# A change to a kernel

A Trainium2 kernel in raw Bass. Each change is traced through the code before it is run; then its result is given, and at the end why.

## The inputs

From the reference program:

~~~python
kernel_name = 'mk_adj_resnorm_d1_adj_r2_e5d22d'
_drawn_inputs = setup_inputs
def setup_inputs(seed: int=0):
    np.random.seed(seed)
    _w = jnp.asarray
    def _rec_inputs():
        import jax
        import jax.numpy as jnp
        _gk = jax.random.key(seed)
        x = 0.0002141 + 1 * jax.random.normal(jax.random.fold_in(_gk, 1), (128, 64, 384), jnp.float32)
        _a = jax.random.bernoulli(jax.random.fold_in(_gk, 2), 0.125, (128, 64, 64))
        _a = jnp.logical_or(_a, jnp.swapaxes(_a, -1, -2))
        _a = jnp.logical_or(_a, jnp.eye(64, dtype=bool))
        adj = _a.astype(jnp.int32)
        return (x, adj)
    x, adj = _rec_inputs()
    def _L0_gnn_setup():
        import jax, jax.numpy as jnp
        import numpy as np
        B, S, HID, DEP, DS, NTYPES = (8, 128, 384, 64, 384, 45)
        NEG = -1000000000.0
        key = jax.random.key(seed)
        ks = jax.random.split(key, 10)
        sc = lambda fan_in: 1.0 / np.sqrt(fan_in)
        return {'h': jax.random.normal(ks[0], (B, S, HID), dtype=jnp.float32), 'dep_type_matrix': jax.random.randint(ks[1], (B, S, S), 0, NTYPES), 'dep_emb_table': jax.random.normal(ks[2], (NTYPES, DEP), dtype=jnp.float32), 'W1_w': jax.random.normal(ks[3], (HID + DEP, DS), dtype=jnp.float32) * sc(HID + DEP), 'W1_b': jnp.zeros((DS,), dtype=jnp.float32), 'W2_w': jax.random.normal(ks[4], (HID + DEP, DS), dtype=jnp.float32) * sc(HID + DEP), 'W2_b': jnp.zeros((DS,), dtype=jnp.float32), 'gcn_w': jax.random.normal(ks[5], (HID, HID), dtype=jnp.float32) * sc(HID), 'gcn_b': jnp.zeros((HID,), dtype=jnp.float32), 'Wo_w': jax.random.normal(ks[6], (DS, HID), dtype=jnp.float32) * sc(DS), 'Wo_b': jnp.zeros((HID,), dtype=jnp.float32)}
    _L0_gnn_all = _L0_gnn_setup()
    _L0_gnn_in = {k: v for k, v in _L0_gnn_all.items() if k in ('dep_emb_table', 'W1_w', 'W1_b', 'W2_w', 'W2_b', 'gcn_w', 'gcn_b', 'Wo_w', 'Wo_b')}
    del _L0_gnn_all
    return {'x': x, 'adj': adj, 'L0_gnn_dep_emb_table': _L0_gnn_in['dep_emb_table'], 'L0_gnn_W1_w': _L0_gnn_in['W1_w'], 'L0_gnn_W1_b': _L0_gnn_in['W1_b'], 'L0_gnn_W2_w': _L0_gnn_in['W2_w'], 'L0_gnn_W2_b': _L0_gnn_in['W2_b'], 'L0_gnn_gcn_w': _L0_gnn_in['gcn_w'], 'L0_gnn_gcn_b': _L0_gnn_in['gcn_b'], 'L0_gnn_Wo_w': _L0_gnn_in['Wo_w'], 'L0_gnn_Wo_b': _L0_gnn_in['Wo_b']}
def setup_inputs(seed=0):
    import zlib
    import numpy as np
    out = dict(_drawn_inputs(seed))
    spreads = {'L0_gnn_W1_b': (0.0, 0.1),
     'L0_gnn_W2_b': (0.0, 0.1),
     'L0_gnn_gcn_b': (0.0, 0.1),
     'L0_gnn_Wo_b': (0.0, 0.1)}
    factors = {}
    for name, (base, spread) in spreads.items():
        noise = np.random.default_rng([zlib.crc32(name.encode()), seed]).standard_normal(out[name].shape)
        drawn = base * np.exp(spread * noise) if base else spread * noise
        out[name] = jnp.asarray(drawn.astype(out[name].dtype))
    for name, factor in factors.items():
        out[name] = (out[name] * factor).astype(out[name].dtype)
    return out
~~~

## The kernel

This version passes the check below. Parts that the changes do not touch are left out, as marked.

~~~python
from contextlib import ExitStack
import concourse.bass as bass
from concourse import mybir
F32 = mybir.dt.float32
F32R = mybir.dt.float32r
I32 = mybir.dt.int32
ALU = mybir.AluOpType
ACT = mybir.ActivationFunctionType
AX_X = mybir.AxisListType.X
AX_XY = mybir.AxisListType.XY
P = 128
NEG = 1.0e9
EPS = 1e-5
WARM_UP = 3
def gnn_layernorm_kernel(nc, x, x_t, adj, adj_t, edge, biases, w1_t, w2_t, gcn_w, wo_w, wo_b, out):
    HID, TOKENS = x_t.shape
    NODES = adj.shape[2]
    EDIM, NTYPES = edge.shape[0], edge.shape[1] - 2 * HID
    C = HID // P
    PAIRS = 4
    GT = PAIRS * P
    GROUPS = TOKENS // GT
    HALVES = PAIRS // 2
    HW = HID + 2
    MIX = PAIRS * NODES
    LAST = GROUPS - 1
# ... lines 27 to 36 left out
    with ExitStack() as ctx:
        def sb(name, shape, dt=F32):
            return ctx.enter_context(nc.sbuf_tensor(name, shape, dt))
        def sem(name):
            return ctx.enter_context(nc.semaphore(name))
# ... lines 42 to 71 left out
        srow = sb("srow", [P, PAIRS])
        rel = sb("rel", [P, PAIRS, NODES])
        nmax = sb("nmax", [P, PAIRS])
        prob = sb("prob", [P, PAIRS, NODES])
# ... lines 76 to 78 left out
        weights = sb("weights", [P, PAIRS, NODES])
        at_sb = sb("at_sb", [P, MIX])
        hs_sb = sb("hs_sb", [P, C, GT])
        hs_hi = sb("hs_hi", [P, C, GT], F32R)
# ... lines 83 to 94 left out
        general = sb("general", [1, 1], I32)
        kinds = sb("kinds", [P, NTYPES], I32)
        ones = sb("ones", [P, 1])
        c1_all = sb("c1_all", [P, C, NTYPES])
        c2_all = sb("c2_all", [P, C, NTYPES])
        c12_all = sb("c12_all", [P, C, NTYPES])
        u_all = sb("u_all", [P, C, NTYPES])
        r_all = sb("r_all", [P, C, NTYPES])
        k_all = sb("k_all", [P, NTYPES])
        xu_sb = sb("xu_sb", [P, NTYPES])
        xr_sb = sb("xr_sb", [P, NTYPES])
        onehot = sb("onehot", [P, NODES, NTYPES])
        pick_u = sb("pick_u", [P, NODES])
        pick_r = sb("pick_r", [P, P])
        edges = sb("edges", [P, NODES])
        banks = ctx.enter_context(nc.psum_tensor("banks", [P, 8, 512], F32))
        bank = [banks[:, i, :] for i in range(8)]
        PROJ_BANK = [bank[4], bank[2], bank[3]]
        MIX_BANK = ((6, 6, 4), (7, 7, 5))
        VALUE_BANK = bank[1:5]
        score = bank[0]
        M_BANK = bank[5:8]
        PROJ0_BANK = bank[5:8]
        PROJ1_BANK = [bank[5], bank[2], bank[3]]
        C_BANK = bank[3], bank[4]
        edge_loaded = [sem(f"edge_loaded{i}") for i in range(2)]
        emb_ready = sem("emb_ready")
        bias_loaded = sem("bias_loaded")
        w12_loaded = [sem(f"w12_loaded{c}") for c in range(C)]
        gcn_loaded = sem("gcn_loaded")
        wob_loaded = sem("wob_loaded")
        wo_loaded = sem("wo_loaded")
        xt0_loaded = sem("xt0_loaded")
        xt_loaded = [sem(f"xt_loaded{i}") for i in range(2)]
        x_loaded = [sem(f"x_loaded{i}") for i in range(2)]
        adj_loaded = [sem(f"adj_loaded{i}") for i in range(2)]
        stored = [sem(f"stored{i}") for i in range(2)]
        max_zero = sem("max_zero")
        adjmax = sem("adjmax")
        rowmax_ready = sem("rowmax_ready")
        rowmax_mm = sem("rowmax_mm")
        allmax_ready = sem("allmax_ready")
        general_ready = sem("general_ready")
        ident_zero = sem("ident_zero")
        ident_ready = sem("ident_ready")
        warm_zero = sem("warm_zero")
        ones_ready = sem("ones_ready")
# ... lines 142 to 160 left out
        proj_mm = sem("proj_mm")
        gt_ready = sem("gt_ready")
        score_mm = sem("score_mm")
        value_mm = sem("value_mm")
        hg_ready = sem("hg_ready")
        srow_ready = sem("srow_ready")
        masked = sem("masked")
        expd = sem("expd")
        normed = sem("normed")
        turn_mm = sem("turn_mm")
        at_ready = sem("at_ready")
        mix_begun = sem("mix_begun")
        mix_mm = sem("mix_mm")
        hsr = sem("hsr")
        hshi = sem("hshi")
        hslo = sem("hslo")
        out_mm = sem("out_mm")
        added = sem("added")
        statd = sem("statd")
        aggrd = sem("aggrd")
# ... lines 181 to 214 left out
        def is_general(eng):
            eng.wait_ge(general_ready, 1)
            return eng.value_load(general[0:1, 0:1], min_val=0, max_val=1) > 0
        def f32(ap):
            return ap.bitcast(F32)
        def out_bank(g, q):
            if static(g, LAST - 2) and HALVES <= q:
                return bank[q - 1]
            if static(g, LAST - 1):
                return bank[(3, 1, 2, 3)[q]]
            if static(g, LAST):
                return bank[q + 1]
            return bank[(5, 6, 7, 1)[q]]
        def column(g, q):
            return q + PAIRS * max(g - (LAST - 2), 0) if isinstance(g, int) else q
        def x_home(g, slot):
            if static(g, LAST):
                return xt_sb[:, 0].rearrange("p c t -> p (c t)").rearrange("p (q d) -> p q d", d=HID)
            return x_sb[:, slot]
        def y_home(g, slot):
            if static(g, LAST):
                return xt_sb[:, 1].rearrange("p c t -> p (c t)").rearrange("p (q d) -> p q d", d=HID)
            return y_sb[:, slot]
        def hs_home(g):
            return (xt_hi[:, 0], xt_lo[:, 0]) if static(g, LAST - 1) else (hs_hi, hs_lo)
        def run(eng, body):
            body(0, 0)
            body(1, 1)
            with eng.Fori(0, (GROUPS - 4) // 2) as i:
                body(2 * i + 2, 0)
                body(2 * i + 3, 1)
            body(LAST - 1, 0)
            body(LAST, 1)
        def static(g, n):
            return isinstance(g, int) and g == n
        def before(g, n):
            return not isinstance(g, int) or g < n
        def half(g, slot):
            return g // 2 if isinstance(g, int) else (g - slot) // 2
        STORES = [HALVES * (GROUPS // 2), HALVES * (GROUPS // 2 - 1) + PAIRS]
        block = ctx.enter_context(nc.Block())
        @block.sync
        def _(sp):
            def load_adj(g, slot):
                for e in range(2):
                    sp.dma_start(adj_sb[e * NODES:(e + 1) * NODES, slot], adj_rows[g][e]).then_inc(adj_loaded[slot], 16)
# ... lines 261 to 274 left out
            def body(g, par):
                if before(g, GROUPS - 2):
                    sp.wait_ge(score_mm, g + 1)
                    sp.wait_ge(xlo, g + 1)
                    sp.dma_start(xt_sb[:, par], xt_cols[g + 2]).then_inc(xt_loaded[par], 16)
                    sp.wait_ge(masked, 3 * (g + 1))
                    sp.wait_ge(adjmax, g + 1)
                    load_adj(g + 2, par)
                if not static(g, 0):
                    if before(g, LAST - 1):
                        sp.wait_ge(added, PAIRS * g)
                        sp.dma_start(x_sb[:, 1 - par], x_rows[g + 1]).then_inc(x_loaded[1 - par], 16)
                    elif static(g, LAST - 1):
                        sp.wait_ge(score_mm, g + 1)
                        sp.wait_ge(xlo, g + 1)
                        sp.dma_start(x_home(LAST, 1), x_rows[LAST]).then_inc(x_loaded[1], 16)
                    for h in range(HALVES):
                        qs = slice(2 * h, 2 * h + 2)
                        if static(g, LAST - 1) and h == 1:
                            continue
                        if static(g, LAST):
                            if h == 0:
                                sp.wait_ge(y_end, 1)
                                sp.dma_start(out_rows[g - 2][:, 2:4], y_sb[:, par, 2:4]).then_inc(stored[par], 16)
                            sp.wait_ge(y_end, h + 2)
                        else:
                            sp.wait_ge(y_ready, HALVES * (g - 1) + h + 1)
                        sp.dma_start(out_rows[g - 1][:, qs], y_sb[:, 1 - par, qs]).then_inc(stored[1 - par], 16)
            sp.dma_start(x_sb[:, 1], x_rows[1]).then_inc(x_loaded[1], 16)
            run(sp, body)
            for q in range(PAIRS):
                if q < PAIRS - 1:
                    sp.wait_ge(y_end, q + 4)
                else:
                    sp.wait_ge(y_ready, HALVES * (LAST - 1))
                sp.dma_start(out_rows[LAST][:, q], y_home(LAST, 1)[:, q]).then_inc(stored[1], 16)
# ... lines 311 to 321 left out
                    sp.wait_ge(pair_y_ready, n + 1)
                    sp.dma_start(out_pair[n], y_sb[:, 0, 0, :]).then_inc(pair_stored, 16)
                sp.wait_ge(pair_stored, 1 + 16 * (TOKENS // P))
        @block.tensor
        def _(pe):
            def three(acc, a_hi, a_lo, b_hi, b_lo, first, last):
                pe.matmul(acc, a_hi, b_hi, start=first, stop=False)
                pe.matmul(acc, a_hi, b_lo, start=False, stop=False)
                return pe.matmul(acc, a_lo, b_hi, start=False, stop=last)
            def proj(g, par, into=PROJ_BANK):
                if not (static(g, 0) or static(g, 1)):
                    pe.wait_ge(hg_ready, PAIRS * (g + 1))
                for f in range(C):
                    if static(g, 1) and 0 < f:
                        pe.wait_ge(hg_ready, PAIRS + f + 1)
                    fs = slice(f * P, (f + 1) * P)
                    for c in range(C):
                        mm = three(into[f][:, 0:GT], m_hi[:, c, fs], m_lo[:, c, fs],
                                   xt_hi[:, par, c, :], xt_lo[:, par, c, :], c == 0, c == C - 1)
                    mm.then_inc(proj_mm, 1)
            def score_stage(g, par):
                pe.wait_ge(gt_ready, C * (g + 1))
                for n in range(PAIRS):
                    for c in range(C):
                        for e in range(2):
                            q, h = HALVES * e + n // 2, n % 2
                            ts = slice(q * P + h * NODES, q * P + (h + 1) * NODES)
                            mm = pe.matmul(score[e * NODES:(e + 1) * NODES, n * NODES:(n + 1) * NODES],
                                           gt_sb[:, c, ts], xt_sb[:, par, c, ts], start=(c == 0), stop=(c == C - 1))
                mm.then_inc(score_mm, 1)
            def value(g, par, q):
                if static(g, 0):
                    if q == 0:
                        pe.wait_ge(xt0_lo, 1)
                    elif q == 2:
                        pe.wait_ge(xlo, 1)
                elif q == 0:
                    pe.wait_ge(xlo, g + 1)
                    if static(g, 1):
                        pe.wait_ge(hg_ready, PAIRS)
                    elif not static(g, 2):
                        pe.wait_ge(added, PAIRS * (g - 2))
                elif q == 3 and not static(g, 1):
                    pe.wait_ge(hshi, C * (g - 1))
                ts = slice(q * P, (q + 1) * P)
                for c in range(C):
                    if static(g, 0) and q == 0:
                        pe.wait_ge(gcn_lo_ready, C + c + 1)
                    mm = three(VALUE_BANK[q][:, 0:HW], xt_hi[:, par, c, ts], xt_lo[:, par, c, ts],
                               gcn_hi[:, c, :], gcn_lo[:, c, :], c == 0, c == C - 1)
                mm.then_inc(value_mm, 1)
            def turned(q):
                at = q % HALVES * P + q // HALVES * NODES
                return slice(at, at + NODES)
            def turn(g):
                pe.wait_ge(normed, 2 * (g + 1))
                for v in range(HALVES):
                    mm = pe.transpose(score[:, v * P:(v + 1) * P],
                                      weights[:, 2 * v:2 * v + 2, :].rearrange("p h n -> p (h n)"), ident[:])
                mm.then_inc(turn_mm, 1)
            def mix(g, par):
                pe.wait_ge(at_ready, g + 1)
                pe.wait_ge(hg_ready, PAIRS * (g + 1))
                if not static(g, LAST):
                    pe.wait_ge(gt_ready, C * (g + 1) + 1)
                    if not static(g, 0):
                        pe.wait_ge(added, PAIRS * (g - 1) + (2 if static(g, LAST - 1) else 3))
                pe.sem_inc(mix_begun, 1)
                def pass_of(*streams):
                    for q in range(PAIRS):
                        for f, h in streams:
                            at = MIX * (f % 2)
                            rows = slice(h * NODES, (h + 1) * NODES)
                            for e in range(2):
                                mm = pe.matmul(
                                    bank[MIX_BANK[h][f]][e * NODES:(e + 1) * NODES, at + q * NODES:at + (q + 1) * NODES],
                                    hg_sb[rows, par, q, f * P + e * NODES:f * P + (e + 1) * NODES],
                                    at_sb[rows, turned(q)], start=True, stop=True)
                    return mm
                pass_of((0, 1), (2, 0))
                pass_of((1, 1), (0, 0))
                pass_of((2, 1), (1, 0)).then_inc(mix_mm, 1)
            def out_high(g, q, c):
                ts = slice(q * P, (q + 1) * P)
                acc = out_bank(g, q)[:, 0:HID]
                pe.matmul(acc, hs_home(g)[0][:, c, ts], wo_hi[:, c, :], start=(c == 0), stop=False)
                pe.matmul(acc, hs_home(g)[0][:, c, ts], wo_lo[:, c, :], start=False, stop=False)
            def out_low(g, q, c):
                ts = slice(q * P, (q + 1) * P)
                mm = pe.matmul(out_bank(g, q)[:, 0:HID], hs_home(g)[1][:, c, ts], wo_hi[:, c, :],
                               start=False, stop=(c == C - 1))
                if c == C - 1:
                    mm.then_inc(out_mm, 1)
            def warm(n):
                for _ in range(n):
                    pe.matmul(VALUE_BANK[0][:, 0:HID], attn[:, 0, :], attn[:, 0:C, :].rearrange("p q n -> p (q n)"),
                              start=True, stop=True)
# ... lines 419 to 423 left out
            for c in range(C):
                for n, w, emb in ((0, w1e_sb, emb1_sb), (1, w2e_sb, emb2_sb)):
                    mm = pe.matmul(C_BANK[n][:, c:c + 1], w[:, c * P:(c + 1) * P], emb[:, 1:2], start=True, stop=True)
            mm.then_inc(c_mm, 1)
            for c in range(C):
                pe.wait_ge(w12_loaded[c], 32)
                if c == 0:
                    pe.wait_ge(c2_ready, 1)
                for d in range(C):
                    mm = pe.matmul(M_BANK[d][:, 0:HID + 1], w1t_sb[:, c, d * P:(d + 1) * P], w2t_sb[:, c, :],
                                   start=(c == 0), stop=(c == C - 1))
                    if c == C - 1:
                        mm.then_inc(m_mm, 1)
            def r_stage(d):
                for c in range(C):
                    pe.matmul(score[:, d:d + 1], w2t_sb[:, c, d * P:(d + 1) * P], c1_sb[:, c:c + 1],
                              start=(c == 0), stop=(c == C - 1))
            pe.wait_ge(c1_ready, 1)
            r_stage(0)
            r_stage(1)
            value(0, 0, 0)
            r_stage(2)
            pe.wait_ge(ones_ready, 1)
            pe.wait_ge(c12_sb_ready, 1)
            pe.matmul(score[:, C:2 * C], ones[:].to_broadcast([P, P]), c12_sb[:],
                      start=True, stop=True).then_inc(rk_mm, 1)
            value(0, 0, 1)
            pe.wait_ge(m_lo_ready, C)
            pe.wait_ge(xlo, 1)
            proj(0, 0, PROJ0_BANK)
            value(0, 0, 2)
            value(0, 0, 3)
            def out(g, qs):
                for q in qs:
                    if q == 0 and not static(g, LAST - 1):
                        pe.wait_ge(hslo, C * (g + 1))
                    if static(g, LAST - 2) and q == 2:
                        pe.wait_ge(hg_ready, PAIRS * LAST + 1)
                    elif static(g, LAST - 1) and 0 < q:
                        pe.wait_ge(added, PAIRS * (g - 1) + q + 2)
                    elif q == PAIRS - 1 and before(g, LAST - 2):
                        pe.wait_ge(hg_ready, PAIRS * (g + 2) + 1)
                    for c in range(C):
                        if static(g, LAST - 1) and q == 0:
                            pe.wait_ge(hshi, C * LAST if c == 0 else C * g + c + 1)
                        out_high(g, q, c)
                        if static(g, LAST - 1) and q == 0:
                            pe.wait_ge(hslo, C * g + c + 1)
                        out_low(g, q, c)
            def out_last(g):
                for c in range(C):
                    pe.wait_ge(hshi, C * g + c + 1)
                    for q in range(2):
                        if c == 0:
                            pe.wait_ge(added, PAIRS * (g - 1) + q + 2)
                        out_high(g, q, c)
                    pe.wait_ge(hslo, C * g + c + 1)
                    for q in range(2):
                        out_low(g, q, c)
                pe.wait_ge(added, PAIRS * g)
                for q in range(2, PAIRS):
                    for c in range(C):
                        out_high(g, q, c)
                        out_low(g, q, c)
            def body(g, par):
                if not static(g, 0):
                    mix(g - 1, 1 - par)
                score_stage(g, par)
                if static(g, LAST):
                    out(g - 2, (2, 3))
                    out(g - 1, (0, 1))
                    turn(g)
                    out(g - 1, (2,))
                    mix(g, par)
                    out(g - 1, (3,))
                    return
                for q in range(PAIRS):
                    value(g + 1, 1 - par, q)
                if static(g, 0):
                    pe.wait_ge(ident_ready, 1)
                else:
                    if static(g, 1):
                        pe.wait_ge(wo_lo_ready, 1)
                    out(g - 1, range(2 if static(g, LAST - 1) else PAIRS))
                turn(g)
                proj(g + 1, 1 - par, PROJ1_BANK if static(g, 0) else PROJ_BANK)
            run(pe, body)
            out_last(LAST)
            pe.wait_ge(rowmax_ready, 1)
            pe.wait_ge(at_ready, GROUPS)
            pe.transpose(score[0:1, 0:P], row_max[:], ident[:]).then_inc(rowmax_mm, 1)
            with pe.If(is_general(pe)):
                for slot in range(2):
                    pe.wait_ge(stored[slot], 1 + 16 * STORES[slot])
                for n, w, emb in ((0, w1e_sb, emb1_sb), (1, w2e_sb, emb2_sb)):
                    for c in range(C):
                        mm = pe.matmul(bank[1 + n][:, c * NTYPES:(c + 1) * NTYPES], w[:, c * P:(c + 1) * P], emb,
                                       start=True, stop=True)
                mm.then_inc(c_all_mm, 1)
                pe.wait_ge(c_all_ready, 1)
                pe.wait_ge(c12_ready, 1)
                for n, (w, c_all) in enumerate(((w1t_sb, c2_all), (w2t_sb, c1_all))):
                    for f in range(C):
                        for c in range(C):
                            pe.matmul(bank[3 + n][:, f * NTYPES:(f + 1) * NTYPES], w[:, c, f * P:(f + 1) * P],
                                      c_all[:, c, :], start=(c == 0), stop=(c == C - 1))
                for c in range(C):
                    mm = pe.matmul(bank[5][:, 0:NTYPES], ones[:].to_broadcast([P, P]), c12_all[:, c, :],
                                   start=(c == 0), stop=(c == C - 1))
                mm.then_inc(tables_mm, 1)
                pe.wait_ge(tables_ready, 1)
                with pe.Fori(0, TOKENS // P) as n:
# ... lines 536 to 542 left out
                    for acc, table in ((bank[2][:, 0:HID], gcn_sb), (bank[3][:, 0:NTYPES], u_all),
                                       (bank[4][:, 0:NTYPES], r_all)):
                        for c in range(C):
                            mm = pe.matmul(acc, xt_sb[:, 0, c, 0:P], table[:, c, :],
                                           start=(c == 0), stop=(c == C - 1))
                    mm.then_inc(pair_x_mm, 1)
                    pe.wait_ge(pair_x_ready, n + 1)
                    for c in range(C):
                        pe.matmul(score[:, 0:P], gt_sb[:, c, 0:P], xt_sb[:, 0, c, 0:P], start=(c == 0), stop=False)
                    pe.wait_ge(pair_pick, 6 * n + 3)
                    pe.matmul(score[:, 0:P], pick_r[:], ident[:], start=False, stop=True).then_inc(pair_score_mm, 1)
                    pe.wait_ge(pair_attn, n + 1)
                    pe.transpose(score[:, P:2 * P], attn[:, 0, :], ident[:]).then_inc(pair_turn_mm, 1)
                    pe.wait_ge(pair_at_ready, n + 1)
                    for f in range(C):
                        mm = pe.matmul(bank[5][:, f * P:(f + 1) * P], hg_sb[:, 0, 0, f * P:(f + 1) * P],
                                       at_sb[:, 0:P], start=True, stop=True)
                    mm.then_inc(pair_mix_mm, 1)
                    pe.wait_ge(pair_hs_ready, n + 1)
                    for c in range(C):
                        mm = pe.matmul(bank[6][:, 0:HID], hs_sb[:, c, 0:P], wo_sb[:, c, :],
                                       start=(c == 0), stop=(c == C - 1))
                    mm.then_inc(pair_out_mm, 1)
        @block.scalar
        def _(act):
# ... lines 568 to 572 left out
            def split_x(g, slot):
                act.wait_ge(xt_loaded[slot], 16 * (half(g, slot) + 1))
                act.copy(xt_hi[:, slot], xt_sb[:, slot]).then_inc(xhi, 1)
            def project_out(g, of=PROJ_BANK):
                for f in range(C):
                    act.wait_ge(proj_mm, C * g + f + 1)
                    act.activation(gt_sb[:, f, :], of[f][:, 0:GT], ACT.Identity,
                                   bias=r_sb[:, f:f + 1]).then_inc(gt_ready, 1)
            def row_terms(g, slot):
                act.wait_ge(hg_ready, PAIRS * (g + 1))
                for e in range(2):
                    for h in range(2):
                        at, of = slice(e * NODES, (e + 1) * NODES), slice(h * NODES, (h + 1) * NODES)
                        a = act.activation(srow[at, h:PAIRS:2], hg_sb[of, slot, HALVES * e:HALVES * (e + 1), HID], ACT.Identity,
                                           bias=k_sb[of, 0:1])
                a.then_inc(srow_ready, 1)
            def normalise_last(g, slot, n, pairs):
                act.wait_ge(nmr_ready, n)
                for q in pairs:
                    at = column(g, q)
                    a = act.activation(y_home(g, slot)[:, q, :], y_home(g, slot)[:, q, :], ACT.Identity,
                                       bias=nmr[:, at:at + 1], scale=rstd[:, at:at + 1])
                a.then_inc(y_end, 1)
            act.wait_ge(xt0_loaded, 16)
            act.copy(xt_hi[:, 0, :, 0:GT // 2], xt_sb[:, 0, :, 0:GT // 2]).then_inc(xt0_hi, 1)
            act.wait_ge(gcn_loaded, 16)
            for c in range(C):
                act.copy(gcn_hi[:, c, 0:HID], gcn_sb[:, c, :]).then_inc(gcn_hi_ready, 1)
            for d in range(C):
                act.wait_ge(m_mm, d + 1)
                act.copy(gcn_hi[:, d, HID:HW],
                         M_BANK[d][:, HID:HID + 1].to_broadcast([P, 2])).then_inc(gcn_hi_ready, 1)
            act.wait_ge(xt_loaded[0], 16)
            act.copy(xt_hi[:, 0, :, GT // 2:GT], xt_sb[:, 0, :, GT // 2:GT]).then_inc(xhi, 1)
            for d in range(C):
                act.wait_ge(gcn_lo_ready, C + d + 1)
                act.copy(m_hi[:, d, :], M_BANK[d][:, 0:HID]).then_inc(m_hi_ready, 1)
            split_x(1, 1)
            act.wait_ge(wo_loaded, 16)
            act.copy(wo_hi[:], wo_sb[:]).then_inc(wo_hi_ready, 1)
            act.wait_ge(rk_ready, 2)
            act.wait_ge(bias_loaded, 16)
            project_out(0, PROJ0_BANK)
            row_terms(0, 0)
            def mixed(f):
                at, b0, b1 = MIX * (f % 2), MIX_BANK[0][f], MIX_BANK[1][f]
                halves = banks[:, b0:b1 + 1, at:at + MIX]
                return halves.rearrange("p h (q n) -> p h q n", n=NODES)
            def by_graph(row):
                return row.rearrange("p (q h n) -> p h q n", h=2, n=NODES)
            def weigh(g):
                act.wait_ge(masked, 3 * (g + 1))
                for q in range(PAIRS):
                    a = act.activation(prob[:, q, :], rel[:, q, :], ACT.Exp, bias=nmax[:, q:q + 1],
                                       accum_out=psum_row[:, q:q + 1])
                a.then_inc(expd, 1)
            def hidden(g):
                act.wait_ge(mix_mm, g + 1)
                for f in range(C):
                    act.activation(by_graph(hs_sb[:, f, :]), mixed(f), ACT.Relu,
                                   bias=gb_sb[:, f:f + 1]).then_inc(hsr, 1)
                    act.activation(by_graph(hs_home(g)[0][:, f, :]), mixed(f), ACT.Relu,
                                   bias=gb_sb[:, f:f + 1]).then_inc(hshi, 1)
            def body(g, par):
                if not static(g, 0):
                    hidden(g - 1)
                weigh(g)
                if before(g, LAST - 1):
                    split_x(g + 2, par)
                if before(g, LAST):
                    row_terms(g + 1, 1 - par)
                act.wait_ge(turn_mm, g + 1)
                act.copy(at_sb[:], score[:, 0:MIX]).then_inc(at_ready, 1)
                if before(g, LAST):
                    project_out(g + 1, PROJ1_BANK if static(g, 0) else PROJ_BANK)
                else:
                    hidden(g)
            run(act, body)
            normalise_last(LAST - 2, 1, 1, (2, 3))
            normalise_last(LAST - 1, 0, 2, (0, 1))
            normalise_last(LAST - 1, 0, 3, (2, 3))
            for q in range(PAIRS - 1):
                normalise_last(LAST, 1, q + 4, (q,))
            with act.If(is_general(act)):
                with act.Fori(0, TOKENS // P) as n:
                    act.wait_ge(pair_rel, 5 * (n + 1))
                    act.activation(prob[:, 0, :], rel[:, 0, :], ACT.Exp, bias=nmax[:, 0:1],
                                   accum_out=psum_row[:, 0:1]).then_inc(pair_exp, 1)
                    act.wait_ge(pair_turn_mm, n + 1)
                    act.copy(at_sb[:, 0:P], score[:, P:2 * P]).then_inc(pair_at_ready, 1)
                    act.wait_ge(pair_mix_mm, n + 1)
                    for f in range(C):
                        a = act.activation(hs_sb[:, f, 0:P], bank[5][:, f * P:(f + 1) * P], ACT.Relu,
                                           bias=gb_sb[:, f:f + 1])
                    a.then_inc(pair_hs_ready, 1)
        @block.vector
        def _(dve):
            def value_out(g, slot, q):
                dve.wait_ge(value_mm, PAIRS * g + q + 1)
                dve.tensor_copy(hg_sb[:, slot, q, :], VALUE_BANK[q][:, 0:HID + 1]).then_inc(hg_ready, 1)
            def add_x(g, slot, q):
                if q == 0:
                    dve.wait_ge(xb, g + 1)
                    if not static(g, LAST):
                        dve.wait_ge(stored[slot], 1 + 16 * HALVES * half(g, slot))
                dve.wait_ge(out_mm, PAIRS * g + q + 1)
                dve.tensor_tensor(y_home(g, slot)[:, q, :], out_bank(g, q)[:, 0:HID], x_home(g, slot)[:, q, :],
                                  ALU.add).then_inc(added, 1)
            def statistics(g, slot, q):
                dve.wait_ge(added, PAIRS * g + q + 1)
                dve.bn_stats(stats[:, q, :], y_home(g, slot)[:, q, :]).then_inc(statd, 1)
            def residual(g, slot, q):
                add_x(g, slot, q)
                statistics(g, slot, q)
            def moments(g, pairs):
                for q in pairs:
                    a = dve.bn_aggr(mv[:, column(g, q), :], stats[:, q, :])
                a.then_inc(aggrd, 1)
            def normalise(g, slot, n, pairs):
                dve.wait_ge(rstd_ready, HALVES * g + n)
                for q in pairs:
                    at = column(g, q)
                    a = dve.tensor_scalar(y_home(g, slot)[:, q, :], y_home(g, slot)[:, q, :], mv[:, at, 0:1], rstd[:, at:at + 1],
                                          ALU.subtract, ALU.mult)
                a.then_inc(y_ready, 1)
# ... lines 698 to 730 left out
            value_out(0, 0, 1)
            dve.wait_ge(rk_mm, 1)
            dve.tensor_copy(r_sb[:], score[:, 0:C]).then_inc(rk_ready, 1)
            dve.tensor_reduce(k_sb[:], score[:, C:2 * C], AX_X, ALU.add).then_inc(rk_ready, 1)
            dve.wait_ge(wo_hi_ready, 1)
            dve.tensor_tensor(wo_lo[:], wo_sb[:], f32(wo_hi[:]), ALU.subtract).then_inc(wo_lo_ready, 1)
            for q in range(2, PAIRS):
                value_out(0, 0, q)
            def most(slot):
                dve.tensor_tensor(adj_max[:], adj_max[:], adj_sb[:, slot], ALU.max).then_inc(adjmax, 1)
            def low_half(g, chunks):
                for f in chunks:
                    dve.wait_ge(hsr, C * g + f + 1)
                    dve.wait_ge(hshi, C * g + f + 1)
                    dve.tensor_tensor(hs_home(g)[1][:, f, :], hs_sb[:, f, :], f32(hs_home(g)[0][:, f, :]),
                                      ALU.subtract).then_inc(hslo, 1)
            def body(g, par):
                dve.wait_ge(score_mm, g + 1)
                dve.wait_ge(negm, g + 1)
                dve.wait_ge(srow_ready, g + 1)
                for q in range(PAIRS):
                    a = dve.scalar_tensor_tensor(rel[:, q, :], score[:, q * NODES:(q + 1) * NODES],
                                                 srow[:, q:q + 1], adj_sb[:, par, q, :], ALU.add, ALU.mult)
                a.then_inc(masked, 1)
                dve.wait_ge(masked, 3 * g + 1)
                dve.tensor_tensor(rel[:], rel[:], neg_sb[:, par], ALU.add).then_inc(masked, 1)
                dve.wait_ge(masked, 3 * g + 2)
                dve.tensor_reduce(nmax[:], rel[:], AX_X, ALU.max, negate=True).then_inc(masked, 1)
                if static(g, LAST):
                    low_half(g - 1, range(C))
                    add_x(g - 2, par, 2)
                elif static(g, 0):
                    value_out(1, 1, 0)
                    value_out(1, 1, 1)
                else:
                    value_out(g + 1, 1 - par, 0)
                    low_half(g - 1, range(C))
                    value_out(g + 1, 1 - par, 1)
                dve.wait_ge(expd, g + 1)
                dve.reciprocal(rsum[:], psum_row[:]).then_inc(normed, 1)
                dve.wait_ge(normed, 2 * g + 1)
                dve.tensor_tensor(weights[:], prob[:], rsum[:].rearrange("p (q o) -> p q o", o=1)
                                  .to_broadcast([P, PAIRS, NODES]), ALU.mult).then_inc(normed, 1)
                if static(g, LAST):
# ... lines 775 to 793 left out
                    moments(g - 1, (2, 3))
                    return
                value_out(g + 1, 1 - par, 2)
                value_out(g + 1, 1 - par, 3)
                if static(g, 0):
                    dve.wait_ge(max_zero, 1)
                    most(par)
                    return
                whole = before(g, LAST - 1)
                residual(g - 1, 1 - par, 0)
# ... lines 804 to 811 left out
                most(par)
                moments(g - 1, (2, 3) if whole else (0, 1))
                normalise(g - 1, 1 - par, 1, (0, 1))
                if whole:
# ... lines 816 to 821 left out
            dve.wait_ge(rowmax_mm, 1)
            dve.tensor_reduce(all_max[:], score[0:1, 0:P], AX_X, ALU.max).then_inc(allmax_ready, 1)
            dve.wait_ge(allmax_ready, 1)
            dve.tensor_scalar(general[:], all_max[:], 1.0, None, ALU.is_gt).then_inc(general_ready, 1)
            normalise(LAST, 1, PAIRS, (PAIRS - 1,))
            with dve.If(is_general(dve)):
# ... lines 828 to 845 left out
                def spread(row):
                    return row.rearrange("p (o t) -> p o t", o=1).to_broadcast([P, NODES, NTYPES])
                with dve.Fori(0, TOKENS // P) as n:
                    dve.wait_ge(pair_x_mm, n + 1)
# ... lines 850 to 855 left out
                    for side, row in ((1, xr_sb), (0, xu_sb)):
                        done = 6 * n + (0 if side else 3)
                        if not side:
                            dve.wait_ge(pair_pick, done)
                        dve.tensor_tensor(onehot[:], adj_sb[:, side, 0, :].rearrange("p (m o) -> p m o", o=1)
# ... lines 861 to 866 left out
                        if side:
                            for h in range(2):
                                ps = slice(h * NODES, (h + 1) * NODES)
                                a = dve.tensor_reduce(pick_r[ps, ps], onehot[ps], AX_X, ALU.add)
                        else:
                            a = dve.tensor_reduce(pick_u[:], onehot[:], AX_X, ALU.add)
                        a.then_inc(pair_pick, 1)
                    dve.wait_ge(pair_score_mm, n + 1)
                    dve.wait_ge(pair_pick, 6 * (n + 1))
                    for h in range(2):
                        ps = slice(h * NODES, (h + 1) * NODES)
                        a = dve.tensor_tensor(rel[ps, 0, :], score[ps, ps], pick_u[ps], ALU.add)
                    a.then_inc(pair_rel, 1)
                    dve.tensor_scalar(edges[:], adj_sb[:, 0, 0, :], 0, None, ALU.not_equal).then_inc(pair_rel, 1)
                    dve.wait_ge(pair_rel, 5 * n + 2)
                    dve.tensor_scalar(neg_sb[:, 0, 0, :], edges[:], NEG, -NEG, ALU.mult, ALU.add)
                    dve.tensor_tensor(rel[:, 0, :], rel[:, 0, :], edges[:], ALU.mult).then_inc(pair_rel, 1)
                    dve.wait_ge(pair_rel, 5 * n + 3)
                    dve.tensor_tensor(rel[:, 0, :], rel[:, 0, :], neg_sb[:, 0, 0, :], ALU.add).then_inc(pair_rel, 1)
                    dve.wait_ge(pair_rel, 5 * n + 4)
                    dve.tensor_reduce(nmax[:, 0:1], rel[:, 0, :], AX_X, ALU.max, negate=True).then_inc(pair_rel, 1)
                    dve.wait_ge(pair_exp, n + 1)
                    dve.reciprocal(rsum[:, 0:1], psum_row[:, 0:1]).then_inc(pair_rsum, 1)
# ... lines 890 to 910 left out
        def _(pool):
            def split_x(g, slot):
                pool.wait_ge(xhi, g + 1)
                pool.tensor_tensor(xt_lo[:, slot], xt_sb[:, slot], f32(xt_hi[:, slot]),
                                   ALU.subtract).then_inc(xlo, 1)
            def mask(g, slot):
                pool.tensor_scalar(neg_sb[:, slot], adj_sb[:, slot], NEG, -NEG, ALU.mult, ALU.add).then_inc(negm, 1)
            def bias_x(g, slot):
                pool.wait_ge(x_loaded[slot], 16 * (half(g, slot) + 1))
                pool.tensor_tensor(x_home(g, slot), x_home(g, slot),
                                   wob_sb[:].rearrange("p (o n) -> p o n", o=1).to_broadcast([P, PAIRS, HID]),
                                   ALU.add).then_inc(xb, 1)
            def inverse_std(g, part, qs):
                n = HALVES * g + part + 1
                qs = slice(column(g, qs.start), column(g, qs.start) + qs.stop - qs.start)
                pool.wait_ge(aggrd, n)
                pool.tensor_tensor(veps[:, qs], mv[:, qs, 1], eps_sb[:, qs], ALU.add).then_inc(veps_ready, 1)
                pool.wait_ge(veps_ready, n)
                pool.tensor_tensor(rstd[:, qs], veps[:, qs], mhalf[:, qs], ALU.pow).then_inc(rstd_ready, 1)
            def shift(g, part, pairs):
                pool.wait_ge(rstd_ready, HALVES * g + part + 1)
                for q in pairs:
                    at = column(g, q)
                    a = pool.tensor_scalar(nmr[:, at:at + 1], mv[:, at, 0:1], rstd[:, at:at + 1], -1.0, ALU.mult, ALU.mult)
                a.then_inc(nmr_ready, 1)
# ... lines 936 to 940 left out
            pool.affine_select(out=ident[:], in_=ident[:], compare_op=ALU.not_equal, fill=1.0, base=0,
                               pattern=[[-1, P]], channel_multiplier=1).then_inc(ident_ready, 1)
            pool.wait_ge(adj_loaded[0], 32)
            mask(0, 0)
# ... lines 945 to 947 left out
            def body(g, par):
                if static(g, LAST):
                    inverse_std(g - 2, 1, slice(2, 4))
                    shift(g - 2, 1, (2, 3))
                    for h in range(HALVES):
                        inverse_std(g - 1, h, slice(2 * h, 2 * h + 2))
                        shift(g - 1, h, (2 * h, 2 * h + 1))
                    return
                pool.wait_ge(normed, 2 * (g + 1))
                pool.wait_ge(adj_loaded[1 - par], 32 * (half(g + 1, 1 - par) + 1))
                bias_x(g, par)
                mask(g + 1, 1 - par)
                if before(g, LAST - 1):
                    split_x(g + 2, par)
                else:
                    bias_x(LAST, 1)
                if not static(g, 0):
                    inverse_std(g - 1, 0, slice(0, 2))
                    if before(g, LAST - 1):
                        inverse_std(g - 1, 1, slice(2, 4))
# ... lines 968 to 978 left out
def kernel(x, adj, L0_gnn_dep_emb_table, L0_gnn_W1_w, L0_gnn_W1_b, L0_gnn_W2_w, L0_gnn_W2_b,
# ... lines 980 to 986 left out
    def columns(b):
        return np.asarray(b).reshape(-1, P).T
    laid_out = {
        "x": x,
# ... lines 991 to 1003 left out
    for name, a in laid_out.items():
        a = np.ascontiguousarray(a)
        arrays[f"in_{name}_dram"] = a
        args.append(nc.dram_tensor(f"in_{name}_dram", a.shape, mybir.dt.from_np(a.dtype), kind="ExternalInput").ap())
    out = nc.dram_tensor("out_0_dram", x.shape, F32, kind="ExternalOutput").ap()
    gnn_layernorm_kernel(nc, *args, out)
    result = run_bass_kernel_spmd(nc, [arrays], core_ids=[0])
    return result.results[0]["out_0_dram"]
~~~

## The check

Each version is built for the chip and then run in the instruction-level simulator with its race detector on. The run must end, and the outputs must be finite and agree with the reference within bounds. A version can fail by a data race, a semaphore race, a deadlock, NaN or inf, wrong values, a read of memory that it has not written, or a refusal by the build. The simulator fills memory that was never written with NaN and refuses most reads of bytes that still belong to an earlier tile.

## Change 1, to the kernel above

~~~diff
--- before.py
+++ after.py
@@ -113,6 +113,8 @@
         MIX_BANK = ((6, 6, 4), (7, 7, 5))
         VALUE_BANK = bank[1:5]
         score = bank[0]
+        SCORE_BANK = bank[0], bank[1], bank[2], bank[0]
+        TURN_BANK = bank[5]
         M_BANK = bank[5:8]
         PROJ0_BANK = bank[5:8]
         PROJ1_BANK = [bank[5], bank[2], bank[3]]
@@ -340,15 +342,25 @@
                                    xt_hi[:, par, c, :], xt_lo[:, par, c, :], c == 0, c == C - 1)
                     mm.then_inc(proj_mm, 1)
             def score_stage(g, par):
-                pe.wait_ge(gt_ready, C * (g + 1))
-                for n in range(PAIRS):
-                    for c in range(C):
+                def graphs(n, blocks):
+                    for c in blocks:
                         for e in range(2):
                             q, h = HALVES * e + n // 2, n % 2
                             ts = slice(q * P + h * NODES, q * P + (h + 1) * NODES)
-                            mm = pe.matmul(score[e * NODES:(e + 1) * NODES, n * NODES:(n + 1) * NODES],
+                            mm = pe.matmul(SCORE_BANK[n][e * NODES:(e + 1) * NODES, n * NODES:(n + 1) * NODES],
                                            gt_sb[:, c, ts], xt_sb[:, par, c, ts], start=(c == 0), stop=(c == C - 1))
-                mm.then_inc(score_mm, 1)
+                    return mm
+                if static(g, LAST):
+                    pe.wait_ge(added, PAIRS * (g - 2))
+                elif not (static(g, 0) or static(g, 1)):
+                    pe.wait_ge(added, PAIRS * (g - 1))
+                pe.wait_ge(gt_ready, C * g + 2)
+                for n in range(PAIRS - 1):
+                    graphs(n, (0, 1))
+                pe.wait_ge(gt_ready, C * (g + 1))
+                for n in range(PAIRS - 1):
+                    graphs(n, (2,))
+                graphs(PAIRS - 1, range(C)).then_inc(score_mm, 1)
             def value(g, par, q):
                 if static(g, 0):
                     if q == 0:
@@ -356,6 +368,7 @@
                     elif q == 2:
                         pe.wait_ge(xlo, 1)
                 elif q == 0:
+                    pe.wait_ge(masked, 3 * g - 2)
                     pe.wait_ge(xlo, g + 1)
                     if static(g, 1):
                         pe.wait_ge(hg_ready, PAIRS)
@@ -375,8 +388,14 @@
                 return slice(at, at + NODES)
             def turn(g):
                 pe.wait_ge(normed, 2 * (g + 1))
+                if static(g, 0):
+                    pe.wait_ge(gt_ready, C + 1)
+                elif static(g, LAST):
+                    pe.wait_ge(hshi, C * g)
+                else:
+                    pe.wait_ge(added, PAIRS * (g - 1) + 1)
                 for v in range(HALVES):
-                    mm = pe.transpose(score[:, v * P:(v + 1) * P],
+                    mm = pe.transpose(TURN_BANK[:, v * P:(v + 1) * P],
                                       weights[:, 2 * v:2 * v + 2, :].rearrange("p h n -> p (h n)"), ident[:])
                 mm.then_inc(turn_mm, 1)
             def mix(g, par):
@@ -486,9 +505,13 @@
                         out_high(g, q, c)
                         out_low(g, q, c)
             def body(g, par):
+                if static(g, 1):
+                    pe.wait_ge(ident_ready, 1)
+                if not static(g, 0):
+                    turn(g - 1)
+                score_stage(g, par)
                 if not static(g, 0):
                     mix(g - 1, 1 - par)
-                score_stage(g, par)
                 if static(g, LAST):
                     out(g - 2, (2, 3))
                     out(g - 1, (0, 1))
@@ -499,13 +522,10 @@
                     return
                 for q in range(PAIRS):
                     value(g + 1, 1 - par, q)
-                if static(g, 0):
-                    pe.wait_ge(ident_ready, 1)
-                else:
+                if not static(g, 0):
                     if static(g, 1):
                         pe.wait_ge(wo_lo_ready, 1)
                     out(g - 1, range(2 if static(g, LAST - 1) else PAIRS))
-                turn(g)
                 proj(g + 1, 1 - par, PROJ1_BANK if static(g, 0) else PROJ_BANK)
             run(pe, body)
             out_last(LAST)
@@ -633,19 +653,22 @@
                                    bias=gb_sb[:, f:f + 1]).then_inc(hsr, 1)
                     act.activation(by_graph(hs_home(g)[0][:, f, :]), mixed(f), ACT.Relu,
                                    bias=gb_sb[:, f:f + 1]).then_inc(hshi, 1)
+            def turned_out(g):
+                act.wait_ge(turn_mm, g + 1)
+                act.copy(at_sb[:], TURN_BANK[:, 0:MIX]).then_inc(at_ready, 1)
             def body(g, par):
                 if not static(g, 0):
+                    turned_out(g - 1)
                     hidden(g - 1)
                 weigh(g)
                 if before(g, LAST - 1):
                     split_x(g + 2, par)
                 if before(g, LAST):
                     row_terms(g + 1, 1 - par)
-                act.wait_ge(turn_mm, g + 1)
-                act.copy(at_sb[:], score[:, 0:MIX]).then_inc(at_ready, 1)
                 if before(g, LAST):
                     project_out(g + 1, PROJ1_BANK if static(g, 0) else PROJ_BANK)
                 else:
+                    turned_out(g)
                     hidden(g)
             run(act, body)
             normalise_last(LAST - 2, 1, 1, (2, 3))
@@ -749,7 +772,7 @@
                 dve.wait_ge(negm, g + 1)
                 dve.wait_ge(srow_ready, g + 1)
                 for q in range(PAIRS):
-                    a = dve.scalar_tensor_tensor(rel[:, q, :], score[:, q * NODES:(q + 1) * NODES],
+                    a = dve.scalar_tensor_tensor(rel[:, q, :], SCORE_BANK[q][:, q * NODES:(q + 1) * NODES],
                                                  srow[:, q:q + 1], adj_sb[:, par, q, :], ALU.add, ALU.mult)
                 a.then_inc(masked, 1)
                 dve.wait_ge(masked, 3 * g + 1)
~~~

### Trace

1. Hunks in order.
 - Bank names: `SCORE_BANK = bank[0], bank[1], bank[2], bank[0]` and `TURN_BANK = bank[5]` are added.
 - `score_stage`: graph n writes `SCORE_BANK[n]`; blocks 0 and 1 start at `gt_ready` 3g+2, block 2 after 3(g+1). An `added` wait is new for g≥2.
 - `value`: a wait on `masked` 3g-2 at q==0.
 - `turn`: output moves from bank 0 to bank 5, with waits on `gt_ready`, `hshi` or `added`.
 - PE `body`: turn(g-1) and score(g) now precede mix(g-1). The late turn(g) remains only for LAST.
 - ACT: the `at_sb` copy becomes `turned_out`, reading bank 5, one trip later except for LAST.
 - DVE: the masked add reads `SCORE_BANK[q]`.

2. Sizes. TOKENS=8192, GT=512, GROUPS=16, LAST=15, C=3, HID=384. No SBUF is added. Graph n uses columns 64n to 64n+63, inside a bank. DVE and ACT may read PSUM, and each new instruction has one PSUM tensor input.

3. Accumulation bits. Do interleaved groups clear one another? Graphs 0, 1 and 2 stay open in banks 0, 1 and 2. The Trainium skill's PSUM page puts the zero region at one bank times the written quadrants; the two e halves use quadrants 0-1 and 2-3. Graph 3 starts in bank 0 after graph 0 has ended, and clears bits, not data. No partial sum is lost.

4. Score(0). Banks 1 and 2 last held value(0,·,0) and value(0,·,1). `gt_ready` 2 comes from ACT after `rk_ready` 2, which DVE raises after `value_out(0, 0, 1)`. The DVE queue is FIFO, so bank 2 is free. The line for `value_out` of q=0 is left out; the in-order count `hg_ready` places it earlier.

5. Score(1). proj(1) waits `hg_ready` 6 and 7, covering value_out of q=0 and q=1 (counts 5 and 6). proj(1) f=1 in bank 2 is read before `gt_ready` 5 = 3·1+2. Banks 1 and 2 are free when score(1) writes.

6. Middle trip, g=6. Bank 1: value(6,·,0) is followed in body(5) by out(4, q=3), since `out_bank` gives bank 1. Its reader `add_x(4, ·, 3)` raises `added` to 20, and score(6) waits `PAIRS * (g - 1)` = 20. Bank 2 was read by project_out f=1 at `gt_ready` 20 = 3·6+2. Bank 0 was last read by DVE in trip 5, and turn(5) has waited `normed` 12, which follows it. All three banks close.

7. After score(6), value(7,·,0) writes bank 1 and value(7,·,1) writes bank 2. `pe.wait_ge(masked, 3 * g - 2)` with g=7 asks for 19 = 3·6+1, exactly the add that reads score(6). For value(1) it is 1, the first masked increment. The out of q=3 in bank 1 comes later and inherits that order.

8. Turn bank. turn(0): bank 5 held proj(1) f=0, read at `gt_ready` 4 = C+1. turn(5): bank 5 held out(4, q=0), read at `added` 17 = 4·4+1. turn(14): out(13, q=0), `added` 53. turn(15): mix(14) f=2 h=1 is in bank 5, and `hshi` 45 follows both of its Relus. mix(g) then waits `at_ready` g+1, so the copy out of bank 5 precedes the new write.

9. Does `at_sb` or `weights` lose its order? ACT trip g copies turn(g-1) after `hidden(g-2)` in trip g-1 waited `mix_mm` g-1, so the previous mix has read `at_sb`. DVE writes weights(g) after `expd` g+1, and ACT's weigh(g) follows its wait on `turn_mm` g. Both close. Moving mix(0) also keeps bank 4 safe: ACT's row_terms(1) waits `hg_ready` 8 before `at_ready` 1.

10. Is there a cycle? PE body(6) waits `normed` 12 and `added` 20, both from DVE trip 5, whose out(4) was issued in PE body(5). ACT trip 6 waits `turn_mm` 6, then `mix_mm` 6, both raised by PE without needing ACT's weigh(6). SP waits `score_mm`, then `masked`, all produced ahead. `mix_begun` rises later now, and no waiter on it is in the printed lines. No cycle shows.

11. Trip 14: score(14) writes banks 0, 1, 2, and value(15,·,0) waits `masked` 43 = 3·14+1. out(13, range(2)) uses banks 5 and 6. proj(15) waits `hg_ready` 64. This trip closes.

12. Trip LAST runs no value, so the new `masked` wait is absent. Score(15) waits `added` 52; its banks 1 and 2 are free after proj(15) and `gt_ready` 47. It writes graph 1 to bank 1 and graph 2 to bank 2. Next come `mix(14)` and `out(g - 2, (2, 3))`, that is out(13, 2) and out(13, 3). `if static(g, LAST - 2) and HALVES <= q: return bank[q - 1]` puts these in bank 1 and bank 2. Does anything hold them until DVE has read scores of trip 15?

13. The waits between are listed. mix(14): `at_ready` 15, `hg_ready` 60, `gt_ready` 46, `added` 4·13+2=54. out(13, 2): `hg_ready` `PAIRS * LAST + 1` = 61. The DVE read raises `masked` to 46 in trip 15.
 `added` 54 comes from residuals of group 13 and `hg_ready` 61 from value_out(15, 0), both in DVE trip 14, before that read. `at_ready` 15 is ACT's copy of turn(14), ahead of its own `masked` 48 wait. `gt_ready` 46 is from ACT trip 14. None follows `masked` 46.

14. So `out_high(13, 2, 0)` writes bank 1, columns 0 to 383, while DVE may still read bank 1, columns 64 to 127; out(13, 3) does the same against bank 2, columns 128 to 191. It is also the PE-write and VectorE-read pairing in one bank and quadrant that the Trainium skill's PSUM page calls a collision. The mix in between usually gives DVE time, but orders nothing. The old code kept all scores in bank 0, which these outs never touch.

15. Remaining places. out(14, 0) uses bank 3. out(14, 1) in bank 1 waits `added` 55, raised by `add_x(13, ·, 2)` after the DVE read. turn(15) is ordered by `normed` 32. The row-max transpose in bank 0 waits `at_ready` 16, well after the last score read. Only the two outs of group 13 are loose.

16. Weighing. The unordered pair in the last trip exists on every schedule; values would probably still be right if timing favours DVE, but a race detector should object. No deadlock or earlier fault was found. The forecast is a data race on bank 1, out(13, 2) against the trip 15 score read.

Verdict before the run: it fails with a data race (chance of passing: 7 in 100).

### Result

The version failed with a data race.

~~~text
PsumBankConflict: PSUM bank conflict (core 0): PE WRITE(banks) and the earlier DVE READ(banks) both use PSUM bank 1, partitions 0-31, and nothing orders them: the earlier instruction is DVE instruction #481 and engine PE is only synchronized with DVE instructions through #473.
Prior Instruction I-2345 : DVE TensorScalarPtr out=[dt.float32@rel_set+64:[[256, 128], [1, 64]]] in=[dt.float32@banks_set+576:[[4096, 128], [1, 64]], dt.float32@srow_set+1:[[4, 128], [1, 1]], dt.int32@adj_sb_set+320:[[512, 128], [1, 64]]] op0=AluOpType.add reverse0=False op1=AluOpType.mult reverse1=False apply_transpose=False is_tensor_scalar_addr=False is_scalar_tensor_tensor=True is_tensor_tensor_scan=False negate_second_output=False 
Current Instruction I-1366 :  PE Matmult wait:S[hg_ready]>=61 out=[dt.float32@banks_set+512:[[4096, 128], [1, 384]]] in=[dt.float32r@wo_hi_set:[[1152, 128], [1, 384]], dt.float32r@hs_hi_set+256:[[1536, 128], [1, 128]]] start_tensor_calc=True stop_tensor_calc=False tile_size=(128, 128) tile_position=(0, 0) 
~~~

## Trying a fix

Steps 12 to 14 found this. The PE write I-1366 at offset 512 with `hg_ready` 61 is `out_high(13, 2, 0)`. DVE read #481 at offset 576 is graph 1's masked add of trip 15. PE is synchronized only through #473, so a wait on `masked` 46 must precede the write.

~~~diff
--- before.py
+++ after.py
@@ -479,4 +479,5 @@
                     if static(g, LAST - 2) and q == 2:
                         pe.wait_ge(hg_ready, PAIRS * LAST + 1)
+                        pe.wait_ge(masked, 3 * LAST + 1)
                     elif static(g, LAST - 1) and 0 < q:
                         pe.wait_ge(added, PAIRS * (g - 1) + q + 2)
~~~

`masked` 46 rises on the last of the four adds, so one wait orders out(13, 2) and, by PE queue order, out(13, 3). DVE reaches those adds with `score_mm` 16, `negm` 16 and `srow_ready` 16, none needing the outs. Mix(14) still precedes the wait, so its `mix_begun` increment is not held back by it. The main risk is a hidden fault in left-out lines; the printed bank reuses otherwise close. Chance of passing: 89 in 100.

The patched version passed the check.

The run confirms that nothing else that these inputs execute trips the check, left-out lines included. `adj` holds only 0 and 1, so the `is_general` branches are not taken. The patched version was not run on a chip. The patch cures the fault: PE waits for the trip 15 score reads before it reuses banks 1 and 2. It holds out(13, 2) and the PE work queued behind it until `masked` reaches 46, and keeps the whole change. The single wait covers bank 2 as well, and the printed lines show no other place to mend.

## Why change 1 failed

The deciding rule, which the message and the Trainium skill's PSUM page both state, is that two engines on one PSUM bank and quadrant need an order. Before the change every score lay in bank 0, which `out_bank` never returns, so the outs of group 13 needed no wait for the score reader. A run on a chip could go wrong when the accesses overlap: the PSUM page reports an error status and wrong read data (not run here).

The trace in hindsight. The forecast was right, by the real cause. Steps 12 to 14 decided it, and recounted, all three hold. Step 4 leaned on the left-out `value_out` of q=0, and step 10 left open whether anything waits on `mix_begun`; the patched version's pass shows that neither trips the check. Step 14's remark that mix usually gives DVE time is a guess no run measures. The message names only the bank 1 pair; the bank 2 pair in step 14 is the same fault, not reported. The trace named no separate second fault, and the run showed none.

To carry over. When a PSUM result is moved to banks that other stages also use, list the next writer of each bank in the peeled first and last iterations too, and check that it is ordered after the new reader; a guard placed in a stage that the last trip skips protects nothing there.
